# Deeper prefetch of the edge source parts in the attention-score fetch, with its scratch buffers moved to another part of the arena

A Trainium2 kernel in raw Bass, reviewed for correctness before it was run.

## The reference

~~~python
import numpy as np
import jax
import jax.numpy as jnp
def _softmax(x, axis=-1):
    return jax.nn.softmax(x, axis=axis)
def _gelu(x):
    return jax.nn.gelu(x, approximate=True)
def _silu(x):
    return jax.nn.silu(x)
def _sigmoid(x):
    return jax.nn.sigmoid(x)
def _layernorm(x, axis=-1, eps=1e-05):
    m = jnp.mean(x, axis=axis, keepdims=True)
    v = jnp.var(x, axis=axis, keepdims=True)
    return (x - m) / jnp.sqrt(v + eps)
def _scatter_add(tgt, idx, src, axis=0):
    return tgt.at[idx].add(src)
def _segment_sum(src, seg, n):
    return jax.ops.segment_sum(src, seg, n)
kernel_name = 'mk_gps_d1_gnn_r32_633457'
def setup_inputs(seed: int=0):
    np.random.seed(seed)
    _w = jnp.asarray
    def _rec_inputs():
        import jax
        import jax.numpy as jnp
        _gk = jax.random.key(seed)
        x = -0.0003713 + 1 * jax.random.normal(jax.random.fold_in(_gk, 1), (3125, 256), jnp.float32)
        src = jax.random.randint(jax.random.fold_in(_gk, 2), (50000,), 0, 3125, jnp.int32)
        dst = jnp.minimum((3125 * jax.random.uniform(jax.random.fold_in(_gk, 3), (50000,)) ** 2.0).astype(jnp.int32), 99999)
        _o = jnp.argsort(dst, stable=True)
        src = src[_o]
        dst = dst[_o]
        return (x, src, dst)
    x, src, dst = _rec_inputs()
    def _L0_gnn_setup():
        import jax, jax.numpy as jnp
        import numpy as np
        N_NODES = 50000
        N_EDGES = 25000
        IN_DIM = 256
        HEADS = 4
        HEAD_DIM = 64
        NEG_SLOPE = 0.2
        key = jax.random.key(seed)
        k1, k2, k3, k4, k5 = jax.random.split(key, 5)
        x = jax.random.normal(k1, (N_NODES, IN_DIM), dtype=jnp.float32)
        edge_index = jax.random.randint(k2, (2, N_EDGES), 0, N_NODES, dtype=jnp.int64)
        W = jax.random.normal(k3, (IN_DIM, HEADS * HEAD_DIM), dtype=jnp.float32) * (1.0 / np.sqrt(IN_DIM))
        att_src = jax.random.normal(k4, (HEADS, HEAD_DIM), dtype=jnp.float32) * (1.0 / np.sqrt(HEAD_DIM))
        att_dst = jax.random.normal(k5, (HEADS, HEAD_DIM), dtype=jnp.float32) * (1.0 / np.sqrt(HEAD_DIM))
        bias = jnp.zeros((HEADS * HEAD_DIM,), dtype=jnp.float32)
        return {'x': x, 'edge_index': edge_index, 'W': W, 'att_src': att_src, 'att_dst': att_dst, 'bias': bias}
    _L0_gnn_all = _L0_gnn_setup()
    _L0_gnn_in = {k: v for k, v in _L0_gnn_all.items() if k in ('W', 'att_src', 'att_dst', 'bias')}
    del _L0_gnn_all
    def _L0_mix_setup():
        import jax, jax.numpy as jnp
        import numpy as np
        A, Bc, Cc = (0.5, 1.0, 1.0)
        H = 8
        EPS = 1e-12
        def _normalize(t):
            n = jnp.linalg.norm(t, axis=-1, keepdims=True)
            return t / jnp.maximum(n, EPS)
        key = jax.random.key(seed)
        ks = jax.random.split(key, 5)
        B, N, C = (8, 64, 256)
        D = C // H
        x = jax.random.normal(ks[0], (B, N, C), dtype=jnp.float32)
        Wqkv = jax.random.normal(ks[1], (3 * H * D, C), dtype=jnp.float32) * 0.02
        bqkv = jnp.zeros((3 * H * D,), dtype=jnp.float32)
        Wproj = jax.random.normal(ks[2], (C, H * D), dtype=jnp.float32) * 0.02
        bproj = jnp.zeros((C,), dtype=jnp.float32)
        temperature = jnp.ones((1, H, 1, 1), dtype=jnp.float32)
        return {'x': x, 'Wqkv': Wqkv, 'bqkv': bqkv, 'Wproj': Wproj, 'bproj': bproj, 'temperature': temperature}
    _L0_mix_all = _L0_mix_setup()
    _L0_mix_in = {k: v for k, v in _L0_mix_all.items() if k in ('Wqkv', 'bqkv', 'Wproj', 'bproj', 'temperature')}
    del _L0_mix_all
    def _L0_ffn_setup():
        import jax, jax.numpy as jnp
        import numpy as np
        B, S, D, H, E, K = (8, 256, 256, 1024, 8, 2)
        key = jax.random.key(seed)
        ks = jax.random.split(key, 7)
        s_in = 1.0 / np.sqrt(D)
        s_hid = 1.0 / np.sqrt(H)
        return {'x': jax.random.normal(ks[0], (B, S, D), dtype=jnp.float32), 'Wg': jax.random.uniform(ks[1], (E, D), jnp.float32, -s_in, s_in), 'bg': jax.random.uniform(ks[2], (E,), jnp.float32, -s_in, s_in), 'W1': jax.random.uniform(ks[3], (E, H, D), jnp.float32, -s_in, s_in), 'b1': jax.random.uniform(ks[4], (E, H), jnp.float32, -s_in, s_in), 'W2': jax.random.uniform(ks[5], (E, D, H), jnp.float32, -s_hid, s_hid), 'b2': jax.random.uniform(ks[6], (E, D), jnp.float32, -s_hid, s_hid)}
    _L0_ffn_all = _L0_ffn_setup()
    _L0_ffn_in = {k: v for k, v in _L0_ffn_all.items() if k in ('Wg', 'bg', 'W1', 'b1', 'W2', 'b2')}
    del _L0_ffn_all
    return {'x': x, 'src': src, 'dst': dst, 'L0_gnn_W': _L0_gnn_in['W'], 'L0_gnn_att_src': _L0_gnn_in['att_src'], 'L0_gnn_att_dst': _L0_gnn_in['att_dst'], 'L0_gnn_bias': _L0_gnn_in['bias'], 'L0_mix_Wqkv': _L0_mix_in['Wqkv'], 'L0_mix_bqkv': _L0_mix_in['bqkv'], 'L0_mix_Wproj': _L0_mix_in['Wproj'], 'L0_mix_bproj': _L0_mix_in['bproj'], 'L0_mix_temperature': _L0_mix_in['temperature'], 'L0_ffn_Wg': _L0_ffn_in['Wg'], 'L0_ffn_bg': _L0_ffn_in['bg'], 'L0_ffn_W1': _L0_ffn_in['W1'], 'L0_ffn_b1': _L0_ffn_in['b1'], 'L0_ffn_W2': _L0_ffn_in['W2'], 'L0_ffn_b2': _L0_ffn_in['b2']}
def reference(x, src, dst, L0_gnn_W, L0_gnn_att_src, L0_gnn_att_dst, L0_gnn_bias, L0_mix_Wqkv, L0_mix_bqkv, L0_mix_Wproj, L0_mix_bproj, L0_mix_temperature, L0_ffn_Wg, L0_ffn_bg, L0_ffn_W1, L0_ffn_b1, L0_ffn_W2, L0_ffn_b2):
    import jax
    import jax.numpy as jnp
    def _L0_gnn_ref(x, edge_index, W, att_src, att_dst, bias):
        import jax, jax.numpy as jnp
        import numpy as np
        N_NODES = 50000
        N_EDGES = 25000
        IN_DIM = 256
        HEADS = 4
        HEAD_DIM = 64
        NEG_SLOPE = 0.2
        N = x.shape[0]
        loops = jnp.arange(N, dtype=edge_index.dtype)
        src = jnp.concatenate([edge_index[0], loops])
        dst = jnp.concatenate([edge_index[1], loops])
        h = (x @ W).reshape(N, HEADS, HEAD_DIM)
        a_src = jnp.einsum('nhd,hd->nh', h, att_src)
        a_dst = jnp.einsum('nhd,hd->nh', h, att_dst)
        e = a_src[src] + a_dst[dst]
        e = jax.nn.leaky_relu(e, NEG_SLOPE)
        m = jax.ops.segment_max(e, dst, num_segments=N)
        e = jnp.exp(e - m[dst])
        denom = jax.ops.segment_sum(e, dst, num_segments=N)
        alpha = e / denom[dst]
        msg = alpha[:, :, None] * h[src]
        out = jax.ops.segment_sum(msg, dst, num_segments=N)
        return out.reshape(N, HEADS * HEAD_DIM) + bias
    def _L0_mix_ref(x, Wqkv, bqkv, Wproj, bproj, temperature):
        import jax, jax.numpy as jnp
        import numpy as np
        A, Bc, Cc = (0.5, 1.0, 1.0)
        H = 8
        EPS = 1e-12
        def _normalize(t):
            n = jnp.linalg.norm(t, axis=-1, keepdims=True)
            return t / jnp.maximum(n, EPS)
        B, N, C = x.shape
        D = C // H
        scale = float(D) ** 0.25
        qkv = (x @ Wqkv.T + bqkv).reshape(B, N, 3, H, D)
        qkv = jnp.transpose(qkv, (2, 0, 3, 1, 4))
        q, k, v = (qkv[0], qkv[1], qkv[2])
        q = q * scale
        v1 = jnp.concatenate([jnp.ones((B, H, N, 1), dtype=v.dtype), v], axis=-1)
        qn = _normalize(q) * (scale * temperature)
        kn = _normalize(k) * scale
        vN = v1 / N
        kv_mod = jnp.einsum('bhni,bhnj,bhne->bhije', kn, kn, vN)
        kv = jnp.einsum('bhnd,bhne->bhde', kn, vN)
        vsum = jnp.sum(vN, axis=-2)[:, :, None, :]
        y = A * jnp.einsum('bhni,bhnj,bhije->bhne', qn, qn, kv_mod) + scale ** 2 * Bc * jnp.einsum('bhnd,bhde->bhne', qn, kv) + scale ** 4 * Cc * vsum
        y_norm, y = (y[..., :1], y[..., 1:])
        y = y / y_norm
        out = jnp.transpose(y, (0, 2, 1, 3)).reshape(B, N, H * D)
        return out @ Wproj.T + bproj
    def _L0_ffn_ref(x, Wg, bg, W1, b1, W2, b2):
        import jax, jax.numpy as jnp
        import numpy as np
        B, S, D, H, E, K = (8, 256, 256, 1024, 8, 2)
        gate_scores = jnp.einsum('bsd,ed->bse', x, Wg) + bg
        topk_scores, topk_idx = jax.lax.top_k(gate_scores, K)
        topk_probs = jax.nn.softmax(topk_scores, axis=-1)
        combine = jnp.sum(topk_probs[..., None] * jax.nn.one_hot(topk_idx, E, dtype=x.dtype), axis=-2)
        out = jnp.zeros_like(x)
        for e in range(E):
            h = jax.nn.relu(jnp.einsum('bsd,hd->bsh', x, W1[e]) + b1[e])
            y = jnp.einsum('bsh,dh->bsd', h, W2[e]) + b2[e]
            out = out + combine[..., e:e + 1] * y
        return out
    edge_index = jnp.stack([src, dst])
    xn = _layernorm(x, axis=-1)
    x = x + _L0_gnn_ref(xn, edge_index, L0_gnn_W, L0_gnn_att_src, L0_gnn_att_dst, L0_gnn_bias) + _L0_mix_ref(xn[None], L0_mix_Wqkv, L0_mix_bqkv, L0_mix_Wproj, L0_mix_bproj, L0_mix_temperature)[0]
    x = x + _L0_ffn_ref(_layernorm(x, axis=-1)[None], L0_ffn_Wg, L0_ffn_bg, L0_ffn_W1, L0_ffn_b1, L0_ffn_W2, L0_ffn_b2)[0]
    return x
_drawn_inputs = setup_inputs
def setup_inputs(seed=0):
    import zlib
    import numpy as np
    out = dict(_drawn_inputs(seed))
    spreads = {'L0_gnn_bias': (0.0, 0.1),
     'L0_mix_bqkv': (0.0, 0.1),
     'L0_mix_bproj': (0.0, 0.1),
     'L0_mix_temperature': (1.0, 0.6)}
    factors = {'L0_mix_Wqkv': 8.0, 'L0_ffn_b1': 5.914, 'L0_ffn_b2': 4.648}
    for name, (base, spread) in spreads.items():
        noise = np.random.default_rng([zlib.crc32(name.encode()), seed]).standard_normal(out[name].shape)
        drawn = base * np.exp(spread * noise) if base else spread * noise
        out[name] = jnp.asarray(drawn.astype(out[name].dtype))
    for name, factor in factors.items():
        out[name] = (out[name] * factor).astype(out[name].dtype)
    return out
~~~

## The kernel before

This version passed the check below.

Parts that the change does not touch are left out, as marked.

~~~python
from contextlib import ExitStack, contextmanager
import concourse.bass as bass
from concourse import mybir
F32 = mybir.dt.float32
I32 = mybir.dt.int32
U32 = mybir.dt.uint32
BF16 = mybir.dt.bfloat16
U8 = mybir.dt.uint8
ALU = mybir.AluOpType
ACT = mybir.ActivationFunctionType
X = mybir.AxisListType.X
ds = bass.ds
P = 128
N = 3125
D = 256
E = 50000
GH, GD = 4, 64
MH, MD = 8, 32
NE, HID = 8, 1024
NT = -(-N // P)
TAIL = N - (NT - 1) * P
NP = NT * P
KD = D // P
HC = HID // P
AH = 2 * GH
HROW = D + GH
SQ = MD // 2
QC = P // MD
NQC = SQ // QC
NB = 8
BW = NP // NB
EP = 392
EPAD = EP * P
GE = 256
NG = EPAD // GE
NS = NG + NT - 1
TE = GE // P
NSP = 2 * P
SB = 2
NBT = NS // SB
assert NS % (2 * SB) == 0 and NG * GE == EPAD and BW * NB == NP
ACOL = D + 2 * GH
PAD_DST = 4096
BIG = 1e30
TOPK = 2
JB = 4
XR = D + 2
NJ = (TOPK * N + NE * (P - 1)) // P
NJ += NJ % 2
EPS_LN = 1e-5
EPS_N = 1e-12
QSCALE = float(MD) ** 0.25
assert NE == MH
class Steps:
    def __init__(self, eng, sem):
# ... lines 56 to 66 left out
    def loop(self, first, end, per):
        self.n -= first * per
        with self.eng.Fori(first, end) as i:
            self.i, self.per, self.k = i, per, 0
            yield i
            assert self.k == per, (self.k, per)
        self.i = None
        self.n += end * per
# ... lines 75 to 95 left out
def gps_layer(nc, x, src, dst, wcat, wgt, att_src, att_dst, gbias, bqkv, wpt, bproj, temp,
              wg, bg, w12, b1, b2, out):
    ctx = ExitStack()
    def sb(name, shape, dt=F32):
        return ctx.enter_context(nc.sbuf_tensor(name, shape, dt))
    def sem(name):
        return ctx.enter_context(nc.semaphore(name))
    def dram(name, shape, dt=F32):
        return nc.dram_tensor(name, shape, dt, kind="Internal").ap()
# ... lines 105 to 108 left out
    with ctx:
        XW = 6
        XC = -(-NT // XW)
        LW = 5
        LC = NT // LW
        assert LC * LW == NT
        h_d = dram("h_d", [NP, HROW])
        lo_d = dram("lo_d", [EP * P], BF16)
        hi_d = dram("hi_d", [EP * P], U8)
        sc_d = dram("sc_d", [P, GH * EP])
        src_d = dram("src_d", [NG, GE], I32)
        dst_d = dram("dst_d", [NG, GE], I32)
        max_d = dram("max_d", [NG, GE * (GH + 1)])
        dl_d = dram("dl_d", [NSP, GE], BF16)
        xs_d = dram("xs_d", [NJ * P, XR])
        sum_d = dram("sum_d", [NP + P, D])
        AW = 32000
        GW = 4000
# ... lines 127 to 134 left out
        iota_f = sb("iota_f", [P, P])
        iota_p = sb("iota_p", [P, 1])
        nas = sb("nas", [P, NT, AH])
        d3 = sb("d3", [P, NT * GH * 3], BF16)
        small = sb("small", [P, 740])
        A = arena[:, :]
        G = arena[:, AW:AW + GW]
        C = acc[:, :]
        S = small[:, :]
# ... lines 144 to 149 left out
        STK = 2 * NT * D + KD * NP
        stack = view(A, STK, MH * NP // 2).bitcast(BF16).rearrange("p (h n) -> p h n", h=MH)
        XB = 4
        xn = [view(A, STK + u * D, D) for u in range(XB)]
        xT = view(A, 2 * NT * D, KD * NP, "p (k n) -> p k n", k=KD)
        qn = view(A, STK + NT * D, NT * D, "p (t c) -> p t c", t=NT)
        FW = SQ * MD
        kx = [view(A, STK + u * MH * 48, MH * 48) for u in range(2)]
        phi = [view(A, STK + 2 * MH * 48 + u * MH * FW, MH * FW, "p (h f) -> p h f", h=MH) for u in range(2)]
        f16, kb, vb = ([view(A, STK + 2 * MH * 48 + 2 * MH * FW + (2 * q + u) * D, D) for u in range(2)]
                       for q in range(3))
        split = [view(A, s * NP, NP).bitcast(BF16).rearrange("p (g n) -> p g n", g=KD) for s in range(3)]
        SPW = 800
        SPC = NP // SPW
        NSP_ = KD * SPC
# ... lines 165 to 167 left out
        MW = KD * NP + QC * BW
# ... lines 169 to 176 left out
            MW += P
            return view(A, MW - P, P)
        coef = [[square() for g in range(KD)] for c in range(NQC)]
        cf16 = [square() for g in range(KD)]
        lin = [square() for g in range(KD)]
        gram = [square() for g in range(KD)]
        assert MW <= 2 * NT * D
        sk = [sb(f"sk{g}", [P, 1]) for g in range(KD)]
        sv = [sb(f"sv{g}", [P, 1]) for g in range(KD)]
        pairb = sb("pairb", [3 * MD, NQC, P], BF16)
        pair16 = sb("pair16", [3 * MD, MD], BF16)
        w1_s = view(A, 0, NE * KD * HID, "p (e k n) -> p e k n", e=NE, k=KD)
        w2_s = view(A, NE * KD * HID, NE * HC * D, "p (e c n) -> p e c n", e=NE, c=HC)
        wa_off = 0
        HX = D + AH
        wh_s = view(C, 0, KD * HX, "p (k n) -> p k n", k=KD)
        wq_s = view(C, KD * HX, KD * 3 * D, "p (k n) -> p k n", k=KD)
        bqk_s = view(C, 2064, 2 * D)
        bv_s = view(C, 2576, D)
        bres_s = view(C, 2832, D)
        HB = 4
        hrow = [view(A, 8000 + u * HX, HX) for u in range(HB)]
        qk = [view(C, 4128 + u * 512, 512, "p (h c) -> p h c", c=MD) for u in range(2)]
        qksq = [view(C, 5152 + u * 512, 512, "p (h c) -> p h c", c=MD) for u in range(2)]
        wgt_s = view(G, 0, KD * D, "p (k n) -> p k n", k=KD)
        att_s = view(G, 512, KD * AH, "p (k n) -> p k n", k=KD)
        stats = view(G, 600, NT * 6, "p (t s) -> p t s", s=6)
        mv = view(G, 760, NT * 2, "p (t s) -> p t s", s=2)
        rstd = view(G, 820, NT)
        ssq = [view(G, 860 + u * 16, 16) for u in range(2)]
        rn = [view(G, 900 + u * 16, 16) for u in range(2)]
        tempb = view(G, 940, MH)
        ssmin = view(G, 950, 2 * MH)
        sco = view(G, 2024, EP * GH, "p (h e) -> p h e", h=GH)
        src_i = view(G, 2024 + EP * GH, EP).bitcast(I32)
        fadd = view(C, 2 * EP, EP)
        badd = view(C, 3 * EP, EP)
        mx5 = view(C, 4 * EP, EP * (GH + 1), "p (e h) -> p e h", h=GH + 1)
        fwd = view(C, 9 * EP, EP * GH, "p (e h) -> p e h", h=GH)
        rowv = view(C, 13 * EP, 8 * P, "p (q n) -> p q n", n=P)
        zz = view(C, 13 * EP, 512)
        below = view(G, 1000, EP)
        sl_src = view(C, 4 * EP, 2 * GE, "p (u w) -> p u w", u=2).bitcast(I32)
        sl_dst = view(C, 4 * EP + 2 * GE, 2 * GE, "p (u w) -> p u w", u=2).bitcast(I32)
        fsrc = view(C, 4 * EP + 4 * GE, 2 * GE, "p (u w) -> p u w", u=2)
        fdl = view(C, 4 * EP + 6 * GE, 2 * GE, "p (u w) -> p u w", u=2)
        fdlb = view(C, 13 * EP + 8 * P, GE).bitcast(BF16).rearrange("p (u w) -> p u w", u=2)
        sl_max = view(C, 4 * EP, 2 * GE * (GH + 1), "p (u w c) -> p u w c", u=2, c=GH + 1)
        tables = sb("tables", [P, 2 * NS * TE])[:, :]
        dsc_i = view(tables, 0, EP).bitcast(I32)
        dsc = view(tables, EP, EP)
        tsrc = view(tables, 0, NS * TE, "p (s k) -> p s k", k=TE).bitcast(I32)
        tdl = view(tables, NS * TE, NS * TE, "p (s k) -> p s k", k=TE)
        tmax = view(G, 0, NS * TE * (GH + 1), "p (s k c) -> p s k c", k=TE, c=GH + 1)
# ... lines 231 to 233 left out
        EL = 4
        BO = W2 + (NE - EL) * HC * D
        H = arena[:, BO:AW]
        NBUF = 4
        PIECES = NBT // NBUF - 1
        PIECE = BO // PIECES
# ... lines 240 to 247 left out
        dlb = [v.bitcast(BF16) for v in batch_words(SB * TE * P // 2, count=NBUF)]
        sidx = [v.bitcast(I32) for v in batch_words(SB * TE, count=NBUF)]
        dv = batch_words(SB * TE * GH, "p (k h) -> p k h", h=GH)
        a2 = batch_words(2 * SB * TE * GH, "p (w k h) -> p w k h", w=2, h=GH)
        lk = batch_words(2 * SB * TE * GH, "p (w k h) -> p w k h", w=2, h=GH)
        wl = batch_words(SB * TE * GH, "p (k h) -> p k h", h=GH)
        assert o <= AW - BO, o
        ts_row = sb("ts_row", [1, NSP], I32)
        ptick = sb("ptick", [1, 2])
        ej_row = sb("ej_row", [1, P], I32)
        QO = STK + XB * D
        pd0 = view(A, QO, NQC * P)
        pd1 = view(A, QO + 512, NQC * P)
        pdm = view(A, QO + 1024, NQC * P)
        pde = view(A, QO + 1536, MD)
        pdf = view(A, QO + 1600, 3 * MD)
        zrow = view(C, 3600, XR)
        FP = 2 * GH
        FM = 2 * JB
        NQ = P // JB
        NM = EP * FP
        NHI = 112
        lob = [view(A, u * NM // 2, NM // 2).bitcast(BF16) for u in range(2)]
        hib = [view(A, NM + u * NM // 4, NM // 4).bitcast(U8) for u in range(2)]
        o = NM + NM // 2
        mskd = [view(A, o + u * EP, EP) for u in range(FM)]
        o += FM * EP
        assert o <= 8000
        tsp = view(A, 9100, 3 * NT * GH // 2).bitcast(BF16).rearrange("p (s n) -> p s n", s=3)
        rsel = view(A, 9300, 60)
        hi_of = view(A, 9360, 1)
        lane = view(A, 9361, 2).bitcast(I32)
        lane_f = view(A, 9363, 1)
        part_i = view(A, 9400, EP).bitcast(I32)
        lo_b = view(A, 9800, EP // 2).bitcast(BF16)
        hi_b = view(A, 10000, EP // 4).bitcast(U8)
        fst = [view(A, STK + 3400 + u * EP, EP) for u in range(2)]
        bres2 = view(C, 6200, D)
        rsd = view(G, 970, NT)
        ftc = [view(G, 1000 + g * 512, 512) for g in range(KD)]
        pn = [sb(f"pn{c}", [P, MD]) for c in range(NQC)]
        pn16 = sb("pn16", [P, MD])
        ps = ctx.enter_context(nc.psum_tensor("ps", [P, 8, 512], F32))
        psf = ps[:, :, :].rearrange("p b w -> p (b w)")
        psb = ps[:, 6, 0:256].bitcast(BF16)
        R_ROWS, R_SCAN = 17, 25
        RQ = NB * KD
        done_after = [[t for t in range(NT) if g == KD - 1 and b * BW < (t + 1) * P <= (b + 1) * BW]
                      for b in range(NB) for g in range(KD)]
        s_const = sem("constants_ready")
        s_x = [sem(f"node_rows_loaded{c}") for c in range(XC)]
        s_w = sem("projection_weights_loaded")
        s_att = sem("att_zeroed")
        s_attd = sem("att_loaded")
        v_step, a_step, g_step, p_step = sem("vector_steps"), sem("scalar_steps"), sem("gpsimd_steps"), sem("tensor_steps")
        s_wa = sem("score_weights_product")
        s_wac = sem("score_weights_ready")
        s_wh = sem("h_weights_loaded")
        s_hp = sem("h_products")
        s_var = sem("variances_ready")
        s_sd = sem("deviations_ready")
        s_xn = sem("normalized_tiles")
        s_xt = sem("xn_transposed")
        s_nsp = sem("node_scores_product")
        s_nas = sem("node_scores")
        s_xtc = sem("xn_transposed_in_sbuf")
        s_prj = sem("projected_tiles")
        s_prv = sem("qkv_psum_read")
        s_hst = [sem(f"h_stored{u}") for u in range(HB)]
        s_hrow = sem("h_row_in_sbuf")
        s_sq = sem("queries_and_keys_squared")
        s_ss = sem("squared_norms")
        s_nrm = sem("norms")
        s_prep = sem("score_fetch_inputs")
        s_lod = sem("source_parts_stored")
        s_lol = [sem(f"source_parts_loaded{u}") for u in range(2)]
        s_ohl = sem("low_onehots")
        s_fp = sem("candidate_scores")
        s_fm = sem("scores_selected")
        s_fq = sem("scores_gathered")
        s_fe = sem("score_rows_in_sbuf")
        s_scd = sem("score_rows_stored")
        s_scl = sem("edge_scores_loaded")
        s_qn = sem("q_normalized")
        s_qt = sem("q_transposed")
        s_qtc = sem("q_transposed_in_sbuf")
        s_kx = sem("k_extended")
        s_kb = sem("k_and_v_copied")
        s_phi = sem("pair_features")
        s_kv = sem("pair_features_used")
        s_kvc = sem("coefficient_parts_ready")
        s_cft = sem("coefficient_products")
        s_pair = sem("pair_matrices")
        s_spl = [sem(f"split_part{g}") for g in range(KD)]
        s_stk = [sem(f"stack_loaded{g}") for g in range(KD)]
        s_z = sem("pair_sums")
        s_zs = sem("pair_sums_squared")
# ... lines 345 to 432 left out
        cnt, offs, fo, co, nsl, stt, sex, dif, tile0 = (word(32) for _ in range(9))
        tint = word(32).bitcast(I32)
        ts_p, gs_p, sl_p, tsm, tsc = (word(2) for _ in range(5))
        gs_i = word(2).bitcast(I32)
        chv = word(12, pat="p (q h) -> p q h", h=GH)
        cin = word(12, pat="p (q h) -> p q h", h=GH)
        iota_e, cnt_e, ntl, endj, basej = (word(NE) for _ in range(5))
        nti = word(NE).bitcast(I32)
        ej, ejc = word(1), word(1)
        half32 = word(32)
# ... lines 443 to 446 left out
        mv2 = word(2 * NT, pat="p (t s) -> p t s", s=2)
        assert o <= 740, o
        o = 800
        def tail(n, pat=None, **kw):
# ... lines 451 to 454 left out
        NH = NT * GH
# ... lines 456 to 460 left out
        NX = NT * NE
# ... lines 462 to 473 left out
        g2T = [view(tables, u * D, D, "p (k n) -> p k n", k=KD) for u in range(2)]
        assert o <= GW, o
        wait_s = sb("deviations2", [P, NT])[:, :]
        dif2 = sb("dif2", [P, NT, GH])[:, :, :]
# ... lines 478 to 480 left out
        posf = [sb(f"posf{k}", [P, NT]) for k in range(2)]
        posi = [sb(f"posi{k}", [P, NT], I32) for k in range(2)]
        b1_s = sb("b1_s", [P, NE * HC])
        xrow = view(C, 0, NT * XR, "p (t c) -> p t c", t=NT)
# ... lines 485 to 487 left out
        HH = HID // 2
        EO = 512 + JB * XR
# ... lines 490 to 515 left out
        def _(sp):
# ... lines 517 to 530 left out
            load_edges(dst, dsc_i, s_edst_l)
            sp.dma_start(wh_s[:, :, 0:D], wcat[:, :, 0:D]).then_inc(s_wh, 16)
            sp.dma_start(wq_s, wcat[:, :, D:]).then_inc(s_w, 16)
            sp.dma_start(bqk_s, rows(bqkv, P, 2 * D)).then_inc(s_w, 16)
            sp.dma_start(bv_s, rows(bqkv, P, D, 2 * D)).then_inc(s_w, 16)
            sp.dma_start(tempb, rows(temp, P, MH)).then_inc(s_w, 16)
            def store_scores(q):
                sp.wait_ge(s_fe, q + 1)
                for c in range(JB):
                    sp.dma_start(ap(sc_d, (c * NQ + q * FP) * GH * EP, [[EP, NQ], [1, EP]]),
                                 fst[q % 2][c * NQ:(c + 1) * NQ, :]).then_inc(s_scd, 16)
            sp.wait_ge(s_prep, 1)
            for c in range(JB):
                for t, v in ((lo_d, lo_b), (hi_d, hi_b)):
                    sp.dma_start(ap(t, c * EP, [[JB * EP, NQ], [1, EP]]), v[c * NQ:(c + 1) * NQ, :]).then_inc(s_lod, 16)
            sp.wait_ge(s_esrc, 48)
            sp.dma_start(src_d.rearrange("g w -> (g w)").rearrange("(p e) -> p e", e=EP), src_i).then_inc(s_edst, 16)
            sp.wait_ge(s_edst_l, 48)
            sp.dma_start(dst_d.rearrange("g w -> (g w)").rearrange("(p e) -> p e", e=EP), dsc_i).then_inc(s_edst, 16)
            sp.wait_ge(s_lod, 16 * 2 * JB)
            def load_parts(m):
                u = m % 2
                if m >= 2:
                    sp.wait_ge(s_fq, 2 * (m - 1))
                sp.dma_start(lob[u], rows(lo_d, P, NM, m * NM)).then_inc(s_lol[u], 16)
                sp.dma_start(hib[u][0:NHI, :], rows(hi_d, NHI, NM, m * NM)).then_inc(s_lol[u], 16)
            def store_h(t):
                sp.wait_ge(s_hrow, t + 1)
                sp.dma_start(h_d[t * P:(t + 1) * P, :], hrow[t % HB][:, 0:HROW]).then_inc(s_hst[t % HB], 16)
            load_parts(0)
            load_parts(1)
            for t in range(NT):
                store_h(t)
            for m in range(2, NQ // 2):
                load_parts(m)
                if m % 4 == 2 and m > 2:
                    store_scores(m // 4 - 1)
            store_scores(3)
            sp.wait_ge(s_scd, 16 * 4 * JB)
            sp.dma_start(sco.rearrange("p h e -> p (h e)"), sc_d).then_inc(s_scl, 16)
            sp.dma_start(xs_d.rearrange("(j p) c -> p j c", p=P), ap(zrow, 0, [list(zrow.ap[0]), [0, NJ], [1, XR]]))\
              .then_inc(s_zero, 16)
            sp.dma_start(sum_d[NP:NP + P, :], zrow[:, 0:D]).then_inc(s_zero, 16)
            stack_parts(sp, 0)
            sp.dma_start(wpt_s, wpt).then_inc(s_wpt, 16)
            sp.wait_ge(s_slf, 1)
            for u in range(2):
                sp.dma_start(dl_d[u * P:(u + 1) * P, :], fdlb[:, u, :]).then_inc(s_dlst, 16)
            sp.wait_ge(s_shr, 1)
            sp.dma_start(max_d.rearrange("g w -> (g w)").rearrange("(p e) -> p e", p=P),
                         mx5.rearrange("p e h -> p (e h)")).then_inc(s_mxd, 16)
            sp.wait_ge(s_mor, NT)
            sp.wait_ge(s_dlst, 32)
            def load_batch(b, u, i):
                if late(b, NBUF):
# ... lines 586 to 621 left out
        def _(pool):
# ... lines 623 to 631 left out
            pool.iota(iota_f[:, :], pattern=[[1, P]], base=0, channel_multiplier=0,
                      allow_small_or_imprecise_dtypes=True).then_inc(s_const, 1)
            pool.iota(iota_p[:, :], pattern=[[0, 1]], base=0, channel_multiplier=1,
                      allow_small_or_imprecise_dtypes=True).then_inc(s_const, 1)
            pool.wait_ge(s_const, 5)
# ... lines 637 to 649 left out
            for u in range(2):
                idx = bass.IndirectOffsetOnAxis(gs_i[:, u:u + 1], 0)
                pool.indirect_dma_start(sl_src[:, u, :], None, src_d, idx).then_inc(s_slg, 16)
                pool.indirect_dma_start(sl_dst[:, u, :], None, dst_d, idx).then_inc(s_slg, 16)
            for u in range(HB):
                pool.wait_ge(s_hst[u], 16 * ((NT + HB - 1 - u) // HB))
            st(pool.memset(ptick[:, :], 0.0))
            def slot_maxima():
# ... lines 658 to 689 left out
            def add_results(j, u, i):
# ... lines 691 to 694 left out
                pool.tensor_tensor(ptick[:, 1:2], ptick[:, 0:1], ptick[:, 0:1], ALU.add).then_inc(s_jt, 1)
                pool.indirect_dma_start(sum_d, bass.IndirectOffsetOnAxis(xf[u][:, D:D + 1].bitcast(I32), 0),
                                        ys[u % 2], None, compute_op=ALU.add).then_inc(s_fy, 16)
            pool.wait_ge(s_res, 16)
# ... lines 699 to 702 left out
        def _(act):
            A_ = nc.scalar
# ... lines 705 to 720 left out
            act.wait_ge(s_wa, 1)
            act.copy(wh_s[:, :, D:HX], ps[:, 7, 0:KD * AH].rearrange("p (k n) -> p k n", k=KD)).then_inc(s_wac, 1)
            def keep_T(t, u, i):
                act.wait_ge(s_xt, t + 1)
                A_.copy(xT[:, :, ds(t * P, P)], ps[:, u, 0:D].rearrange("p (k n) -> p k n", k=KD)).then_inc(s_xtc, 1)
            def rows_out(t):
                act.wait_ge(s_hp, t + 1)
                if t >= HB:
                    act.wait_ge(s_hst[t % HB], 16 * (t // HB))
                A_.copy(hrow[t % HB], ps[:, 4 + t % 2, 0:HX]).then_inc(s_hrow, 1)
                act.copy(nas[:, t, :], ps[:, 4 + t % 2, D:HX]).then_inc(s_nas, 1)
            for t in range(NT + 1):
                if t < NT:
# ... lines 734 to 736 left out
            for q in range(4):
                act.wait_ge(s_fq, FP * (q + 1))
                if q >= 2:
                    act.wait_ge(s_scd, 16 * JB * (q - 1))
# ... lines 741 to 779 left out
            for n in range(NSP_ + 1):
                for part in range(2):
                    m = n - part
                    if 0 <= m < NSP_:
                        g, col = m // SPC, slice(m % SPC * SPW, (m % SPC + 1) * SPW)
                        if part:
                            act.wait_ge(s_rem, m + 1)
                        A_.copy(split[part][:, g, col], rem[m % 2] if part else qT[:, g, col]).then_inc(s_spa, 1)
            stack_parts(act, 1)
            for g in range(KD):
# ... lines 790 to 847 left out
        def _(pe):
            MM, TR = nc.tensor.matmul, nc.tensor.transpose
# ... lines 850 to 865 left out
            def h_rows(t):
# ... lines 867 to 869 left out
                for k in range(KD):
                    last = MM(ps[:, 4 + t % 2, 0:HX], xT[:, k, t * P:(t + 1) * P], wh_s[:, k, :],
                              start=(k == 0), stop=(k == KD - 1))
                last.then_inc(s_hp, 1)
            for t in range(NT + 2):
                if t < NT:
                    transpose_x(t, t % XB, t // XB)
                if t == 2:
                    pe.wait_ge(s_wac, 1)
                    pe.wait_ge(s_wh, 16)
                if t >= 2:
                    h_rows(t - 2)
            pe.wait_ge(s_pairb, 1)
            for c in range(NQC):
                last = TR(psb[:, c * MD:(c + 1) * MD], pairb[0:MD, c, :], identb[0:MD, 0:MD])
            last.then_inc(s_pairT, 1)
            pe.wait_ge(s_prep, 2)
            pe.wait_ge(s_nas, NT)
            def candidates(i):
                if i % 2 == 0:
                    pe.wait_ge(s_ohl, i // 2 + 1)
                for c in range(JB):
                    n = i * JB + c
                    if n >= 6:
                        pe.wait_ge(s_fm, n - 5)
                    col = slice((n % FP) * EP, (n % FP + 1) * EP)
                    for s in range(3):
                        last = MM(ps[0:NT * GH, n % 6, 0:EP], tsp[:, s, :], lob[i // 2 % 2][:, col], start=(s == 0), stop=(s == 2))
                    last.then_inc(s_fp, 1)
            def collect(i):
                q, k = i // FP, i % FP
                pe.wait_ge(s_fm, (i + 1) * JB)
                if k == 0 and q >= 2:
                    pe.wait_ge(s_fe, q - 1)
                for c in range(JB):
                    last = MM(ps[c * NQ:(c + 1) * NQ, 6 + q % 2, 0:EP], rsel[0:NT * GH, 28 - 4 * k:60 - 4 * k],
                              mskd[(i * JB + c) % FM][0:NT * GH, :], start=(k == 0), stop=(k == FP - 1), skip_group_check=True)
                last.then_inc(s_fq, 1)
            for i in range(NQ + 1):
                if i < NQ:
                    candidates(i)
                if i:
                    collect(i - 1)
            pe.wait_ge(s_w, 16 * 6)
            def project(t, u, i):
                if late(t, 2):
                    pe.wait_ge(s_prv, t - 1)
                for o_, s in ((ps[:, 3 * u + 1, :], slice(0, 2 * D)), (ps[:, 3 * u + 2, 0:D], slice(2 * D, 3 * D))):
                    for k in range(KD):
# ... lines 919 to 1012 left out
            def use(n):
# ... lines 1014 to 1022 left out
                if c < NQC - 1:
                    return
                col = slice(r // KD * BW, (r // KD + 1) * BW)
                MM(ps[:, 4 + g, 0:BW], lin[g], qT[:, g, col], start=False, stop=False, skip_group_check=True)
                pe.wait_ge(s_z16s, r + 1)
                MM(ps[:, 4 + g, 0:BW], cf16[g], z16, start=False, stop=True, skip_group_check=True).then_inc(s_y, 1)
            for n in range(RQ * NQC + 1):
                if n < RQ * NQC:
                    r, c = n // NQC, n % NQC
                    b, g = r // KD, r % KD
                    col = slice(b * BW, (b + 1) * BW)
                    if n == NQC:
                        pe.wait_ge(s_stk[1], 16 * 3 * QC)
                    if c == 2:
                        if r:
                            pe.wait_ge(s_den, r)
                        MM(ps[:, 6, 0:BW], gram[g], qT[:, g, col], start=True, stop=True).then_inc(s_t, 1)
                        for h in range(QC):
                            last = MM(ps[h * MD:(h + 1) * MD, 7, 0:BW], pair16[:, :], stack[0:3 * MD, g * QC + h, col],
                                      start=True, stop=True)
                        last.then_inc(s_z16, 1)
# ... lines 1044 to 1048 left out
                    for half in range(2):
                        if n:
                            pe.wait_ge(s_zs, 2 * n - 1 + half)
                        for h in (2 * half, 2 * half + 1):
                            last = MM(ps[:, h, 0:BW], pairb[:, c, :], stack[0:3 * MD, g * QC + h, col],
                                      start=True, stop=True)
                        last.then_inc(s_z, 1)
# ... lines 1056 to 1157 left out
        def _(dve):
            V = nc.vector
# ... lines 1160 to 1166 left out
            dve.wait_ge(s_zrow, 1)
            V.tensor_scalar(zrow[:, D:D + 1].bitcast(I32), iota_p[:, :], float(NP), None, ALU.add).then_inc(s_zrow, 1)
            V.memset(ssmin[:, 0:MH], (EPS_N / QSCALE) ** 2)
            V.memset(ssmin[:, MH:2 * MH], EPS_N ** 2)
# ... lines 1171 to 1183 left out
            dve.wait_ge(s_esrc, 48)
            st(V.tensor_scalar(part_i, src_i, P - 1, None, ALU.bitwise_and))
            st(V.tensor_copy(lo_b, part_i))
            st(V.tensor_scalar(part_i, src_i, P.bit_length() - 1, None, ALU.logical_shift_right))
            V.tensor_copy(hi_b, part_i).then_inc(s_prep, 1)
            dve.wait_ge(s_sd, XC)
            st(V.reciprocal(rstd, rsd))
# ... lines 1191 to 1200 left out
            q = slice(0, 3 * MD)
            V.tensor_scalar(pdm[q], pd1[q], 0.0, None, ALU.is_equal)
            st(V.tensor_scalar(pd0[q], pd0[q], 0.0, None, ALU.is_equal))
            st(V.tensor_tensor(pd0[q], pd0[q], pdm[q], ALU.max))
            st(V.tensor_scalar(pdm[q], pd1[q], float(MD), None, ALU.is_equal))
            V.tensor_tensor(pairb[:, :, :].rearrange("p c f -> p (c f)"), pd0[0:3 * MD], pdm[0:3 * MD], ALU.max)\
                .then_inc(s_pairb, 1)
            dve.wait_ge(s_pairb, 1)
            V.tensor_scalar(pdf[q, 0:MD], pde[q, 0:MD], 0.0, None, ALU.is_equal)
            V.tensor_scalar(pdf[q, MD:2 * MD], pde[q, 0:MD], float(SQ), None, ALU.is_equal)
            st(V.tensor_scalar(pdf[q, 2 * MD:3 * MD], pde[q, 0:MD], float(-SQ), None, ALU.is_equal))
            st(V.tensor_tensor(pdf[q, 0:MD], pdf[q, 0:MD], pdf[q, MD:2 * MD], ALU.max))
            st(V.tensor_tensor(pair16[:, :], pdf[q, 0:MD], pdf[q, 2 * MD:3 * MD], ALU.max))
# ... lines 1214 to 1216 left out
            for c in range(NQC):
                ins = V.tensor_scalar(pn[c][:, :], psb[:, c * MD:(c + 1) * MD], -1.0, None, ALU.mult)
            st(ins)
            st(V.tensor_copy(pn[0][0:MD, :], identf[0:MD, 0:MD]))
            V.memset(rsel, 0.0)
            st(V.tensor_copy(lane[:, 0:1], iota_p[:, :]))
            st(V.tensor_scalar(lane[:, 1:2], lane[:, 0:1], GH - 1, None, ALU.bitwise_and))
            st(V.tensor_copy(lane_f, lane[:, 1:2]))
            V.tensor_scalar(rsel[:, 28:28 + GH], iota_f[:, 0:GH], lane_f, None, ALU.is_equal)
            st(V.tensor_scalar(lane[:, 1:2], lane[:, 0:1], 2, None, ALU.logical_shift_right))
            st(V.tensor_copy(hi_of, lane[:, 1:2]))
            dve.wait_ge(s_nas, NT)
            a_s = nas[:, :, 0:GH]
            r0 = dif2
            part = [tsp[:, s, :].rearrange("p (t h) -> p t h", h=GH) for s in range(3)]
            st(V.tensor_copy(part[0], a_s))
            st(V.tensor_tensor(r0, a_s, part[0], ALU.subtract))
            st(V.tensor_copy(part[1], r0))
            st(V.tensor_tensor(r0, r0, part[1], ALU.subtract))
            V.tensor_copy(part[2], r0).then_inc(s_prep, 1)
            def low_onehots(m):
                dve.wait_ge(s_lol[m % 2], 32 * (m // 2) + 32)
                V.tensor_scalar(lob[m % 2], lob[m % 2], iota_p[:, 0:1], None, ALU.is_equal).then_inc(s_ohl, 1)
            low_onehots(0)
            for n in range(P):
                m = n // FP
                if n % FP == 1 and m + 1 < P // FP:
                    low_onehots(m + 1)
                dve.wait_ge(s_fp, n + 1)
                if n >= FM:
                    dve.wait_ge(s_fq, n // JB - 1)
                e = n % FP
                V.scalar_tensor_tensor(mskd[n % FM][0:NT * GH, :], hib[m % 2][0:NT * GH, e * EP:(e + 1) * EP], hi_of[0:NT * GH, 0:1],
                                       ps[0:NT * GH, n % 6, 0:EP], ALU.is_equal, ALU.mult).then_inc(s_fm, 1)
            dve.wait_ge(s_w, 16 * 6)
            dve.wait_ge(s_xn, NT)
            st(V.tensor_tensor(bres_s, bres_s, bres2, ALU.add))
            st(V.tensor_tensor(res[:, :, :], res[:, :, :], under(bres_s, NT), ALU.add))
            def heads(t, u, i):
                dve.wait_ge(s_prj, t + 1)
                V.tensor_tensor(vv[:, ds(t, 1), :].rearrange("p o c -> p (o c)"), ps[:, 3 * u + 2, 0:D], bv_s, ALU.add)
                if late(t, 2):
                    dve.wait_ge(s_qn, t - 1)
                V.tensor_tensor(qk[u].rearrange("p h c -> p (h c)"), ps[:, 3 * u + 1, :], bqk_s, ALU.add).then_inc(s_prv, 1)
            marks = {}
            def norms_a(t, u, i):
                dve.wait_ge(s_nrm, t + 1)
                marks["reciprocals"] = st.mark(V.reciprocal(rn[u], rn[u]))
            def squares_a(t, u, i):
                dve.wait_ge(s_sq, t + 1)
                marks["sums"] = st.mark(V.tensor_reduce(ssq[u], qksq[u], X, ALU.add))
            def norms_b(t, u, i):
                dve.wait_ge(v_step, marks["reciprocals"])
                marks["factors"] = st.mark(V.tensor_tensor(rn[u][:, 0:MH], rn[u][:, 0:MH], tempb, ALU.mult))
# ... lines 1271 to 1279 left out
            a, z = slice(0, NT), slice(1, NT + 1)
            for u in range(HB):
                dve.wait_ge(s_hst[u], 16 * ((NT + HB - 1 - u) // HB))
            def count(t, u, i):
                st(V.tensor_scalar(below, dsc, tile0[:, ds(t, 1)], None, ALU.is_lt, ALU.add, accum_out=cnt[:, ds(t, 1)]))
# ... lines 1285 to 1307 left out
            st(V.tensor_tensor(dif[:, a], fo[:, a], sex[:, a], ALU.subtract))
            V.tensor_copy(sl_p[:, 0:1], iota_p[:, :])
            st(V.tensor_scalar(sl_p[:, 1:2], iota_p[:, :], float(P), None, ALU.add))
            for u in range(2):
                st(V.tensor_scalar(half32[:, a], stt[:, a], sl_p[:, u:u + 1], None, ALU.is_le, ALU.add,
                                   accum_out=ts_p[:, u:u + 1]))
            for u in range(2):
                st(V.scalar_tensor_tensor(half32[:, a], iota_f[:, a], ts_p[:, u:u + 1], dif[:, a],
                                          ALU.is_equal, ALU.mult, accum_out=gs_p[:, u:u + 1]))
            V.tensor_scalar(tsm, ts_p, float(P), None, ALU.mult)
            V.tensor_scalar(tsc, ts_p, float(NT - 1), None, ALU.min).then_inc(s_off, 1)
# ... lines 1319 to 1338 left out
            V.tensor_copy(chv[:, 2, :], ap(dsc, 0, [list(dsc.ap[0]), [0, GH]]))
            st(V.tensor_tensor(fadd[:, 1:EP], dsc[:, 1:EP], dsc[:, 0:EP - 1], ALU.is_equal))
            st(V.tensor_scalar(fadd[:, 1:EP], fadd[:, 1:EP], -1.0, BIG, ALU.add, ALU.mult))
            st(V.tensor_copy(badd[:, 0:EP - 1], fadd[:, 1:EP]))
# ... lines 1343 to 1362 left out
            for m in range(NSP_ + 1):
                if m < NSP_:
                    g, col = m // SPC, slice(m % SPC * SPW, (m % SPC + 1) * SPW)
                    dve.wait_ge(s_spa, max(2 * m, 1))
                    if m >= 2:
                        dve.wait_ge(s_spl[(m - 2) // SPC], (m - 2) % SPC + 1)
                    V.tensor_tensor(rem[m % 2], qT[:, g, col], split[0][:, g, col], ALU.subtract).then_inc(s_rem, 1)
                if m:
                    l = m - 1
                    g, col = l // SPC, slice(l % SPC * SPW, (l % SPC + 1) * SPW)
                    dve.wait_ge(s_spa, min(2 * l + 3, 2 * NSP_))
                    V.tensor_tensor(split[2][:, g, col], rem[l % 2], split[1][:, g, col], ALU.subtract)\
                        .then_inc(s_spl[g], 1)
                if m == SPC:
# ... lines 1377 to 1388 left out
            def edge_stage(r):
# ... lines 1390 to 1409 left out
                if r == R_SCAN + 1:
# ... lines 1411 to 1415 left out
                    V.memset(R7, 0.0)
                    V.tensor_tensor(R3[:, 1:P], R1[:, 1:P], R1[:, 0:n1], ALU.is_equal)
                    st(V.tensor_tensor(R5[:, 1:P], R2[:, 1:P], R1[:, 0:n1], ALU.is_equal))
                    V.tensor_scalar(R5[:, 1:P], R5[:, 1:P], -1.0, BIG, ALU.add, ALU.mult)
                    st(V.tensor_scalar(R3[:, 1:P], R3[:, 1:P], -1.0, BIG, ALU.add, ALU.mult))
# ... lines 1421 to 1434 left out
                if r == R_SCAN + 3:
# ... lines 1436 to 1439 left out
                    V.memset(R6[:, n1:P], -BIG)
                    V.tensor_tensor(R3[:, 0:n1], R2[:, 0:n1], R2[:, 1:P], ALU.is_equal)
                    st(V.tensor_tensor(R7[:, 0:n1], R1[:, 0:n1], R2[:, 1:P], ALU.is_equal))
                    V.tensor_scalar(R5[:, 0:n1], R7[:, 0:n1], -1.0, BIG, ALU.add, ALU.mult)
# ... lines 1444 to 1496 left out
            def onehots(b, u, i):
                v = u % 2
                dve.wait_ge(s_dl[u], 16 * i + 16)
                if late(b, 2):
                    dve.wait_ge(s_dp, b - 1)
                V.tensor_scalar(oht[v], dlb[u], iota_p[:, 0:1], None, ALU.is_equal).then_inc(s_oht, 1)
            def masks(b, u, i):
                if late(b, 2):
# ... lines 1505 to 1662 left out
def kernel(**inputs):
# ... lines 1664 to 1684 left out
    for name, a in arrays.items():
        a = np.ascontiguousarray(a)
        feed[f"in_{name}"] = a
        args.append(nc.dram_tensor(f"in_{name}", a.shape, mybir.dt.from_np(a.dtype), kind="ExternalInput").ap())
    out = nc.dram_tensor("out", (N, D), F32, kind="ExternalOutput").ap()
# ... lines 1690 to 1693 left out
~~~

## The change

The score fetch streams each edge's low and high source parts from DRAM, 16 blocks in all. It turns the low part into one-hots for TensorE and uses the high part to select among candidate scores. The change raises the ring of loaded blocks from two to four, so the first four are requested before the h-row stores and later loads run further ahead. To make room at the bottom of the arena, the h-row staging and the small fetch tables move to `FOFF = STK + NT * D`, the space that the normalised queries take later.

~~~diff
--- before.py
+++ after.py
@@ -194,9 +194,10 @@
         bqk_s = view(C, 2064, 2 * D)
         bv_s = view(C, 2576, D)
         bres_s = view(C, 2832, D)
         HB = 4
-        hrow = [view(A, 8000 + u * HX, HX) for u in range(HB)]
+        FOFF = STK + NT * D
+        hrow = [view(A, FOFF + u * HX, HX) for u in range(HB)]
         qk = [view(C, 4128 + u * 512, 512, "p (h c) -> p h c", c=MD) for u in range(2)]
         qksq = [view(C, 5152 + u * 512, 512, "p (h c) -> p h c", c=MD) for u in range(2)]
         wgt_s = view(G, 0, KD * D, "p (k n) -> p k n", k=KD)
         att_s = view(G, 512, KD * AH, "p (k n) -> p k n", k=KD)
@@ -266,22 +267,23 @@
         FM = 2 * JB
         NQ = P // JB
         NM = EP * FP
         NHI = 112
-        lob = [view(A, u * NM // 2, NM // 2).bitcast(BF16) for u in range(2)]
-        hib = [view(A, NM + u * NM // 4, NM // 4).bitcast(U8) for u in range(2)]
-        o = NM + NM // 2
+        LB = 4
+        lob = [view(A, u * NM // 2, NM // 2).bitcast(BF16) for u in range(LB)]
+        hib = [view(A, LB * NM // 2 + u * NM // 4, NM // 4).bitcast(U8) for u in range(LB)]
+        o = LB * (NM // 2 + NM // 4)
         mskd = [view(A, o + u * EP, EP) for u in range(FM)]
         o += FM * EP
-        assert o <= 8000
-        tsp = view(A, 9100, 3 * NT * GH // 2).bitcast(BF16).rearrange("p (s n) -> p s n", s=3)
-        rsel = view(A, 9300, 60)
-        hi_of = view(A, 9360, 1)
-        lane = view(A, 9361, 2).bitcast(I32)
-        lane_f = view(A, 9363, 1)
-        part_i = view(A, 9400, EP).bitcast(I32)
-        lo_b = view(A, 9800, EP // 2).bitcast(BF16)
-        hi_b = view(A, 10000, EP // 4).bitcast(U8)
+        assert o <= 2 * NT * D
+        tsp = view(A, FOFF + 1100, 3 * NT * GH // 2).bitcast(BF16).rearrange("p (s n) -> p s n", s=3)
+        rsel = view(A, FOFF + 1300, 60)
+        hi_of = view(A, FOFF + 1360, 1)
+        lane = view(A, FOFF + 1361, 2).bitcast(I32)
+        lane_f = view(A, FOFF + 1363, 1)
+        part_i = view(A, FOFF + 1400, EP).bitcast(I32)
+        lo_b = view(A, FOFF + 1800, EP // 2).bitcast(BF16)
+        hi_b = view(A, FOFF + 2000, EP // 4).bitcast(U8)
         fst = [view(A, STK + 3400 + u * EP, EP) for u in range(2)]
         bres2 = view(C, 6200, D)
         rsd = view(G, 970, NT)
         ftc = [view(G, 1000 + g * 512, 512) for g in range(KD)]
@@ -319,9 +321,9 @@
         s_ss = sem("squared_norms")
         s_nrm = sem("norms")
         s_prep = sem("score_fetch_inputs")
         s_lod = sem("source_parts_stored")
-        s_lol = [sem(f"source_parts_loaded{u}") for u in range(2)]
+        s_lol = [sem(f"source_parts_loaded{u}") for u in range(LB)]
         s_ohl = sem("low_onehots")
         s_fp = sem("candidate_scores")
         s_fm = sem("scores_selected")
         s_fq = sem("scores_gathered")
@@ -548,21 +550,21 @@
             sp.wait_ge(s_edst_l, 48)
             sp.dma_start(dst_d.rearrange("g w -> (g w)").rearrange("(p e) -> p e", e=EP), dsc_i).then_inc(s_edst, 16)
             sp.wait_ge(s_lod, 16 * 2 * JB)
             def load_parts(m):
-                u = m % 2
-                if m >= 2:
-                    sp.wait_ge(s_fq, 2 * (m - 1))
+                u = m % LB
+                if m >= LB:
+                    sp.wait_ge(s_fq, 2 * (m - LB + 1))
                 sp.dma_start(lob[u], rows(lo_d, P, NM, m * NM)).then_inc(s_lol[u], 16)
                 sp.dma_start(hib[u][0:NHI, :], rows(hi_d, NHI, NM, m * NM)).then_inc(s_lol[u], 16)
             def store_h(t):
                 sp.wait_ge(s_hrow, t + 1)
                 sp.dma_start(h_d[t * P:(t + 1) * P, :], hrow[t % HB][:, 0:HROW]).then_inc(s_hst[t % HB], 16)
-            load_parts(0)
-            load_parts(1)
+            for m in range(LB):
+                load_parts(m)
             for t in range(NT):
                 store_h(t)
-            for m in range(2, NQ // 2):
+            for m in range(LB, NQ // 2):
                 load_parts(m)
                 if m % 4 == 2 and m > 2:
                     store_scores(m // 4 - 1)
             store_scores(3)
@@ -893,9 +895,9 @@
                     if n >= 6:
                         pe.wait_ge(s_fm, n - 5)
                     col = slice((n % FP) * EP, (n % FP + 1) * EP)
                     for s in range(3):
-                        last = MM(ps[0:NT * GH, n % 6, 0:EP], tsp[:, s, :], lob[i // 2 % 2][:, col], start=(s == 0), stop=(s == 2))
+                        last = MM(ps[0:NT * GH, n % 6, 0:EP], tsp[:, s, :], lob[i // 2 % LB][:, col], start=(s == 0), stop=(s == 2))
                     last.then_inc(s_fp, 1)
             def collect(i):
                 q, k = i // FP, i % FP
                 pe.wait_ge(s_fm, (i + 1) * JB)
@@ -1234,10 +1236,10 @@
             st(V.tensor_copy(part[1], r0))
             st(V.tensor_tensor(r0, r0, part[1], ALU.subtract))
             V.tensor_copy(part[2], r0).then_inc(s_prep, 1)
             def low_onehots(m):
-                dve.wait_ge(s_lol[m % 2], 32 * (m // 2) + 32)
-                V.tensor_scalar(lob[m % 2], lob[m % 2], iota_p[:, 0:1], None, ALU.is_equal).then_inc(s_ohl, 1)
+                dve.wait_ge(s_lol[m % LB], 32 * (m // LB) + 32)
+                V.tensor_scalar(lob[m % LB], lob[m % LB], iota_p[:, 0:1], None, ALU.is_equal).then_inc(s_ohl, 1)
             low_onehots(0)
             for n in range(P):
                 m = n // FP
                 if n % FP == 1 and m + 1 < P // FP:
@@ -1245,9 +1247,9 @@
                 dve.wait_ge(s_fp, n + 1)
                 if n >= FM:
                     dve.wait_ge(s_fq, n // JB - 1)
                 e = n % FP
-                V.scalar_tensor_tensor(mskd[n % FM][0:NT * GH, :], hib[m % 2][0:NT * GH, e * EP:(e + 1) * EP], hi_of[0:NT * GH, 0:1],
+                V.scalar_tensor_tensor(mskd[n % FM][0:NT * GH, :], hib[m % LB][0:NT * GH, e * EP:(e + 1) * EP], hi_of[0:NT * GH, 0:1],
                                        ps[0:NT * GH, n % 6, 0:EP], ALU.is_equal, ALU.mult).then_inc(s_fm, 1)
             dve.wait_ge(s_w, 16 * 6)
             dve.wait_ge(s_xn, NT)
             st(V.tensor_tensor(bres_s, bres_s, bres2, ALU.add))
~~~

## The check

The check is the build for the chip, then a run in the instruction-level simulator with its race detector on. The run must end, and the outputs must be finite and agree with the reference within bounds. The ways it can end:

A. it passes
B. a data race: two accesses to the same memory (SBUF, PSUM or DRAM) that nothing orders, a PSUM bank conflict among them
C. a semaphore race: a wait that different increments can meet, or an increment or clear that is not ordered with a wait and can change what the wait sees
D. deadlock or hang: instructions wait on each other for ever, whether the build finds the cycle, the simulator stops, or the run times out
E. NaN or inf turns up in an output or on the way
F. wrong values: finite, but they differ from the reference by more than the check allows
G. a read of memory that was never written or still holds another tile's data, or an access out of bounds
H. the build refuses the kernel: no space, an operand or instruction that the hardware rules do not allow, or a check of the builder such as low-precision accumulation
I. the chip stops the program with an error

## The review, before the run

**Arena layout.** With `NT * D` = 6400 and `STK` = 19200, `FOFF` is 25600. `NM` is 3136.
- `lob` fills 0–6272, `hib` 6272–9408 and `mskd` 9408–12544. `assert o <= 2 * NT * D` holds, since 12544 ≤ 12800, and `xT` starts at 12800.
- `hrow` fills 25600–26656, `tsp` 26700–26850, and `rsel`, `hi_of` and `lane` 26900–26964. `part_i` is at 27000–27392, `lo_b` at 27400–27596 and `hi_b` at 27600–27698. Every spacing from the old base 8000 is kept.
- The early users above `STK` are `xn` (to 20224), the `pd*` tables (to 21920) and `fst` (22600–23384). None reaches 25600. `qn`, `phi` and `stack` do, but later.

**Moved buffers against `qn` (least trusted place).** The stores from `hrow` are DMA reads. ScalarE's own reuse wait covers only stores up to t = 20, so the last four need another wait before `qn` is written.
- VectorE has one: `dve.wait_ge(s_hst[u], 16 * ((NT + HB - 1 - u) // HB))`. The thresholds are 112, 96, 96 and 96, matching 7, 6, 6 and 6 stores.
- The run of the projection stages is not shown. The wait stands after the stage definitions and beside `count`, which has the same `(t, u, i)` form. The old `hrow` lay in 0–12800, apparently the k and v rows of the same stages, and needed the same protection.
- If another engine writes `qn`, it still needs factors that VectorE produces after `heads`.
- PE's reads of `tsp`, `rsel`, `lob` and `mskd` precede `project` on PE, and `heads` waits on `s_prj`.
- The DMA reads of `lo_b` and `hi_b` end before `sp.wait_ge(s_lod, 16 * 2 * JB)`. VectorE's later `s_lol` waits inherit that.

**Ring reuse.** Block m is read by candidate groups 2m and 2m+1.
- Loading block m overwrites block m−4, whose last group is 2m−7. `s_fq` is then 2m−6, which equals `2 * (m - LB + 1)`.
- `collect` first waits `s_fm >= (i + 1) * JB`, so VectorE's `hib` reads are done too. PE's reads of `lob` come earlier in PE order.

**Load semaphores.** Each load gives 32 to `s_lol[m % LB]`, and the wait is `32 * (m // LB) + 32`. The next load into a slot is issued only after the previous one has been waited for and used. No two loads of one slot share a count in flight, which is the one-semaphore-per-slot practice in the Trainium skill ("DMA: Bandwidth & Descriptors").

**Indices.** PE uses `i // 2 % LB`; VectorE uses `m = n // FP`. With `JB` = 4 and `FP` = 8 these agree. All three consumers and the loader were converted.

**Deadlock.** `store_scores(q)` follows `load_parts(4q + 6)` and needs `s_fq >= 8(q + 1)`.
- Reaching it takes `candidates(8q + 8)`, hence block 4q+4, which is already requested.
- VectorE asks for block m+1 at n = 8m+1. Its load needs `s_fq >= 2m - 4`, that is 8m−16 finished selections.
- Starting the loop at `LB` still stores scores at m = 6, 10 and 14, then the last set. The early `store_h` loop depends on nothing in the fetch.

**Uninitialised reads and numerics.** `hib` is loaded on 112 partitions and read on 100. `lob` is loaded on all 128. Arithmetic, shapes, dtypes and PSUM banks are unchanged.

**Residual doubt.** Hidden lines could place an early scratch in 10098–12544 or 25600–27698, redefine `LB`, or leave no room for two more semaphores. Nothing visible suggests any of these. The `s_scd` reuse of `fst` is as it was.

Chances: A 88%, B 6%, C 1%, D 1%, E 0.5%, F 1.5%, G 1%, H 0.8%, I 0.2%.

Forecast: A.

## The result

The version passed the check. It also gave the right result on a Trainium2 chip.

## Which parts matter

Each of these was run through the same check:

- the change without its part at lines 323 to 554 (from `s_lol = [sem(f"source_parts_loaded{u}") for u in range(2)]`) of the kernel before: was refused by the build ("IndexError: list index out of range /   line 1692, in kernel: gps_layer(nc, *args, out) /   line 1159, in gps_layer: @block.vector")
- the change without its part at lines 897 to 897 (from `last = MM(ps[0:NT * GH, n % 6, 0:EP], tsp[:, s, :], lob[i // 2 % 2][:,`) of the kernel before: failed with a data race ("RaceCondition: Single-core race (core 0) / READ(arena) without proper synchronization with prior op WRITE(arena) that updates source_parts_loaded0 to 48, but this READ only waited on source_parts_loaded0 >= 32. The prior op is SDMA packets on HWDGE queue of SP (qSPDynamicHW) engines 0,1,2,3,4,5,6,7,8,9,10,11,12,13,14,15 (#59 on engine 0). / Prior Instruction I-144 :  SP DMACopy wait:S[scores_gathered]>=2 out=[dt.bfloat16@arena_set:[[72000, 128], [1, 3136]]] in=[dt.bfloat16@lo_d_set+12544:[[0, 128], [1, 3136]]] queue=qSPDynamicHW mode=Copy oob_is_err=True")
- the change without its part at lines 1238 to 1249 (from `dve.wait_ge(s_lol[m % 2], 32 * (m // 2) + 32)`) of the kernel before: deadlocked ("DeadlockException: Deadlock detected! / simulate(): machine quiescent with 30 timeline(s) still parked — deadlock: /   core 0 I-1050: parked on SemWait { wait: SyncWait { sync_type: semaphore, id: 143, ant_name: Some("scores_gathered"), wait_mode: sem_ge_imm, wait_value: Some(8), wait_reg: None }, receive_overhead_ns: 8 }")

## Why

Three engines share the enlarged ring: SP loads a block, VectorE turns `lob` into one-hots and reads `hib`, and TensorE reads `lob`. All three must use the same slot number, VectorE's wait must count by the same depth, and SP's wait must not release a slot before its users are done; the full version passed with the race detector on.

**TensorE's slot.** Its operand is `lob[i // 2 % LB]`. With `i // 2 % 2` kept, the check reported a data race. The named write goes to the start of the arena, which is `lob[0]`, and reads `lo_d_set+12544`. That is 4 × 3136, so it is block 4, sent after `wait:S[scores_gathered]>=2`. Modulo 2 and modulo 4 first differ at block 2, where TensorE would read slot 0 instead of slot 2. By then slot 0 has been released to block 4. The message says the read waited only for `source_parts_loaded0 >= 32`, which covers block 0 alone. It does not name the reading trip; block 2 is the first that fits.

**VectorE's slot and count.** `low_onehots` waits for `32 * (m // LB) + 32` on `s_lol[m % LB]`. With the modulo-2 form kept, the run deadlocked. Counted from the lines:
- At n = 25 VectorE calls `low_onehots(4)`, before that trip's selection. It asks `s_lol[0]` for 96, but blocks 0 and 4 have given only 64. The next 32 come from block 8.
- In SP's order block 8 comes after `load_parts(6)`, `store_scores(0)` and `load_parts(7)`. SP stands in `store_scores(0)`, waiting for `s_fe`.
- ScalarE's first wait there is `act.wait_ge(s_fq, FP * (q + 1))`, value 8. This matches the printed wait on `scores_gathered`.
- TensorE has six collections done. It stands in `candidates(7)` at n = 31, which needs `s_fm` at 26, ahead of `collect(6)` in its order. VectorE has given 25.

So VectorE waits on SP, SP on ScalarE, ScalarE on TensorE, and TensorE on VectorE. In the full version block 4 needs only 64, which block 4's own load supplies.

**Loader and semaphores.** Without this part there are two semaphores, while VectorE still indexes with `m % LB`. Index 2 does not exist, and the build stopped with "list index out of range" in the vector block.

**Slot release.** `sp.wait_ge(s_fq, 2 * (m - LB + 1))` gives 2 for block 4, which is after groups 0 and 1, the users of block 0. `collect` waits for `(i + 1) * JB` selections, so the `hib` reads are finished too. A threshold of `2 * (m - LB)` would let block 4 overwrite slot 0 while it may still be in use (not run).

**Arena.** `lob`, `hib` and `mskd` end at 12544, below `xT` at 12800. Had `hrow` stayed at 8000, it would lie inside `hib` (6272–9408) and reach to 9056 (not run).

**Not settled.** No run leaves out the move to `FOFF`. VectorE's wait on all 25 h stores (7, 6, 6 and 6 per slot) is the likely order before `qn` takes that space, but no run tested it apart from the whole version. Any gain in speed is not shown.

## On a chip

A simulator pass leaves open the real timing of DMA completion, but this version also gave the right result on a Trainium2 chip. In the code each block's two loads share one semaphore and the wait asks for both full counts, 32 more for each block of the slot. The Trainium skill, "DMA: Bandwidth & Descriptors", states that an intermediate count does not show which bytes have landed.

## The review in hindsight

The forecast A was right. The deciding steps were the slot-release count (block m overwrites block m−4, last used by group 2m−7, so `s_fq` must be 2m−6) and the check that "All three consumers and the loader were converted." The runs bear out the second step: leaving TensorE unconverted raced, leaving VectorE unconverted deadlocked, and leaving the loader and semaphores unconverted did not build.

The load-semaphore step, `32 * (m // LB) + 32` against 32 per load, also holds. The deadlocked run asked the same semaphores for counts that the four-slot loader supplies too late.

The place named as least trusted, the moved buffers against `qn`, was not probed by any run with a part left out. The 6% on a data race was a fair margin for it. No real flaw appears in the review.

## What to carry to other kernels

When a ring buffer is deepened, list every engine that computes a slot index, together with the semaphore list, the wait counts and the release threshold, and check that all use the new depth. Find the first trip where the old and new modulus differ. In these runs a reader left on the old modulus raced with a later load, and a waiter left on it deadlocked: by the count above, it asked for increments that could come only after its own progress.
